# A change to a kernel

A Trainium2 kernel in raw Bass. Each change is traced through the code before it is run; then its result is given, and at the end why.

## The inputs

The reference program's inputs, by name, type and shape:

~~~text
x: float32 [8192, 16]
src: int32 [262144]
dst: int32 [262144]
edge_attr_9: float32 [262144, 9]
edge_type_8: int32 [262144]
L0_gnn_weights: int32 [3]
L0_gnn_W1: float32 [25, 64]
L0_gnn_b1: float32 [64]
L0_gnn_W2: float32 [64, 64]
L0_gnn_b2: float32 [64]
L0_gnn_W3: float32 [80, 32]
L0_gnn_b3: float32 [32]
L0_gnn_W4: float32 [32, 10]
L0_gnn_b4: float32 [10]
L1_gnn_W1: float32 [16, 64]
L1_gnn_b1: float32 [64]
L1_gnn_W2: float32 [64, 64]
L1_gnn_b2: float32 [64]
L1_gnn_W3: float32 [64, 16]
L1_gnn_b3: float32 [16]
L2_gnn_W1: float32 [8, 16, 32]
L2_gnn_root1: float32 [16, 32]
L2_gnn_b1: float32 [32]
L2_gnn_W2: float32 [8, 32, 16]
L2_gnn_root2: float32 [32, 16]
L2_gnn_b2: float32 [16]
L3_gnn_W1: float32 [64, 32]
L3_gnn_b1: float32 [64]
L3_gnn_W2: float32 [16, 64]
L3_gnn_b2: float32 [16]
~~~

## The kernel

This version passes the check below. Parts that the changes do not touch are left out, as marked.

~~~python
import concourse.bass as bass
from concourse import mybir
from contextlib import ExitStack
import numpy as np
def gnn_stack_kernel(
    nc, x, src, dst, edge_attr, edge_type, L0_weights, L0_W1, L0_b1, L0_W2, L0_b2, L0_W3, L0_b3, L0_W4, L0_b4,
    L1_W1, L1_b1, L1_W2, L1_b2, L1_W3, L1_b3, L2_W1, L2_root1, L2_b1, L2_W2, L2_root2, L2_b2,
    L3_W1T, L3_b1, L3_W2T, L3_b2, out,
):
    fp32, bf16, fp16, i32 = mybir.dt.float32, mybir.dt.bfloat16, mybir.dt.float16, mybir.dt.int32
    ALU = mybir.AluOpType
    ACT = mybir.ActivationFunctionType
    AX = mybir.AxisListType.X
    P = 128
    N, D = x.shape
    E = src.shape[0]
    EP = E // P
    NT = N // P
    R, _, D2 = L2_W1.shape
    DA = edge_attr.shape[1]
    H = L0_W1.shape[1]
    H3 = L0_W3.shape[1]
    C4 = L0_W4.shape[1]
    USERS = 8
    LAYERS = L0_weights.shape[0]
    J = 64
# ... lines 27 to 38 stand in the diff
    t_inv8 = dram("t_inv8", (N, R))
    t_xdeg = dram("t_xdeg", (N, D + 1))
    S16 = dram("S16", (E + P, D))
    S32 = dram("S32", (E + P, D2))
    S64 = dram("S64", (E + P, H))
    X8 = dram("X8", (E + N, R))
    X17 = dram("X17", (E + N, D + 1))
    idx_rel = dram("idx_rel", (E,), i32)
    hi8_d = dram("hi8_d", (E,))
    lo8_d = dram("lo8_d", (E,))
    by_src = dram("by_src", (N, D))
    srcv = src.rearrange("(p j) -> p j", p=P)
    dstv = dst.rearrange("(p j) -> p j", p=P)
    typv = edge_type.rearrange("(p j) -> p j", p=P)
    relv = idx_rel.rearrange("(p j) -> p j", p=P)
    hi8v = hi8_d.rearrange("(p j) -> p j", p=P)
    lo8v = lo8_d.rearrange("(p j) -> p j", p=P)
    attrv = edge_attr.rearrange("(p j) f -> p (j f)", p=P)
    def edge_rows(t):
# ... lines 58 to 63 stand in the diff
        return c.enter_context(nc.psum_tensor(name, shape, dt))
    class Phase(ExitStack):
        def __init__(self, tag):
            super().__init__()
            self.tag, self.sems = tag, []
        def sem(self, name):
            s = self.enter_context(nc.semaphore(f"{self.tag}_{name}"))
            self.sems.append(s)
            return s
        def sb(self, name, shape, dt=fp32):
            return sb(self, f"{self.tag}_{name}", shape, dt)
        def ps(self, name, shape, dt=fp32):
            return ps(self, f"{self.tag}_{name}", shape, dt)
# ... lines 77 to 82 left out
        def __init__(self, eng, sem, base=0):
# ... lines 84 to 92 left out
    with ctx:
        ident = sb(ctx, "ident", [P, P])
        keep = sb(ctx, "keep", [P, EP])
        wE = sb(ctx, "wE", [P, EP])
        xN = sb(ctx, "xN", [P, NT, D])
# ... lines 98 to 100 left out
        has = sb(ctx, "has", [P, NT])
        dis1 = sb(ctx, "dis1", [P, NT])
        dis3 = sb(ctx, "dis3", [P, NT])
        inv8 = sb(ctx, "inv8", [P, NT, R])
# ... lines 105 to 108 left out
        def setup():
            with Phase("su") as ph:
                d_cur = ph.sb("d_cur", [P, EP], i32)
                d_prev = ph.sb("d_prev", [P, EP], i32)
                s_src = ph.sb("s_src", [P, EP], i32)
                s_typ = ph.sb("s_typ", [P, EP], i32)
                tmpi = ph.sb("tmpi", [P, EP], i32)
                tmpj = ph.sb("tmpj", [P, EP], i32)
                hiD = ph.sb("hiD", [P, EP])
                loD = ph.sb("loD", [P, EP])
                hiS = ph.sb("hiS", [P, EP])
                loS = ph.sb("loS", [P, EP])
                hiS2 = ph.sb("hiS2", [P, EP])
                loS2 = ph.sb("loS2", [P, EP])
                d_next = ph.sb("d_next", [P, 1], i32)
                iot = ph.sb("iot", [P, 512], fp16)
# ... lines 125 to 130 stand in the diff
                ohDl = ph.sb("ohDl", [P, 4, 512], bf16)
                ohSh = ph.sb("ohSh", [P, 4, P], bf16)
                ohSl = ph.sb("ohSl", [P, 4, NT], bf16)
                psD = ph.ps("psD", [P, 512])
                psS = ph.ps("psS", [P, 512])
                psO = ph.ps("psO", [P, 512])
                ltri = ph.sb("ltri", [P, P])
                cnt8 = ph.sb("cnt8", [P, NT, R])
# ... lines 139 to 146 left out
                dummyf = ph.sb("dummyf", [P, NT])
                col = ph.sb("col", [P, 8])
                kcol = ph.sb("kcol", [P, H])
                pcol = ph.sb("pcol", [P, 1], i32)
                eq0 = ph.sb("eq0", [P, EP])
# ... lines 152 to 157 stand in the diff
                s_zf = ph.sem("zero_tile")
                s_idx = ph.sem("indices_ready")
                s_st = ph.sem("stored")
                s_key = ph.sem("keys")
                s_oh = ph.sem("onehots")
# ... lines 163 to 169 left out
                def _(sp):
                    sp.dma_start(d_cur[:, :], dstv).then_inc(s_ld, 16)
                    sp.dma_start(d_prev[:, 1:EP], dstv[:, 0:EP - 1]).then_inc(s_ld, 16)
                    sp.dma_start(d_prev[1:P, 0:1], dstv[0:P - 1, EP - 1:EP], allow_slow_non_contiguous=True).then_inc(s_ld, 16)
                    sp.wait_ge(s_v, 2)
                    sp.dma_start(d_next[0:P - 1, 0:1], dstv[1:P, 0:1], allow_slow_non_contiguous=True).then_inc(s_ld, 16)
                    sp.dma_start(s_src[:, :], srcv).then_inc(s_ld, 16)
                    sp.dma_start(s_typ[:, :], typv).then_inc(s_ld, 16)
# ... lines 178 to 184 stand in the diff
                    sp.dma_start(hi8v, hiS[:, :]).then_inc(s_st, 16)
                    sp.dma_start(lo8v, loS[:, :]).then_inc(s_st, 16)
                    sp.wait_ge(s_x, 48)
                    sp.wait_ge(s_idx, 3)
                    sp.dma_start(node_rows(t_inv8), inv8[:, :, :].rearrange("p t r -> p (t r)")).then_inc(s_st, 16)
                    sp.wait_ge(s_st, 64)
                @block.scalar
                def _(act):
                    act.wait_ge(s_zf, 1)
                    zw = zf.shape[1]
                    for buf, w in ((X8, R), (X17, D + 1)):
                        flat = buf[0:E, :].rearrange("(p j) f -> p (j f)", p=P)
                        for o in range(0, EP * w, zw):
# ... lines 198 to 204 stand in the diff
                            act.wait_ge(s_oh, i * (8 * U) + 4 * U * b + 1)
                            act.wait_ge(s_idx, 2)
                            for k, t in enumerate((hiD, loD, hiS2, loS2)):
                                act.copy(keys[:, b, k, :], t[:, bass.ds(i * (2 * U) + b * U, U)]).then_inc(s_key, 1)
                    act.wait_ge(s_z, 16 * n_zero)
# ... lines 210 to 220 left out
                                    base=-1, pattern=[[1, P]], channel_multiplier=-1).then_inc(s_cst, 1)
                    g.iota(iotf[:, :].bitcast(i32), pattern=[[1, 512]], base=0, channel_multiplier=0).then_inc(s_cst, 1)
                    g.iota(dummy[:, :], pattern=[[1, NT]], base=E, channel_multiplier=NT).then_inc(s_cst, 1)
                    g.iota(pcol[:, :], pattern=[[1, 1]], base=0, channel_multiplier=1).then_inc(s_cst, 1)
                @block.vector
# ... lines 226 to 231 stand in the diff
                    v.sem_inc(s_oh, 4 * U + 1)
                    ch(v.memset(ones[:, :], 1.0))
                    v.wait_ge(s_ld, 7 * 16)
                    v.wait_ge(s_cst, 7)
                    ch.wait()
# ... lines 237 to 244 left out
                    ch.link(v.scalar_tensor_tensor(loD[:, :], tmpi[:, :], float(R), s_typ[:, :], ALU.mult, ALU.add))
                    ch.link(v.scalar_tensor_tensor(tmpj[:, :], s_src[:, :], float(R), s_typ[:, :], ALU.mult, ALU.add))
                    v.sem_inc(s_idx, 1)
# ... lines 248 to 255 left out
                    v.sem_inc(s_idx, 1)
# ... lines 257 to 259 left out
                    ch(v.tensor_tensor(col[:, 1:2], d_cur[:, EP - 1:EP], d_next[:, :], ALU.is_equal))
                    ch(v.tensor_copy(col[:, 5:6], pcol[:, :]))
                    ch.wait()
                    ch.link(v.tensor_scalar(col[:, 2:3], col[:, 0:1], float(EP), None, ALU.is_equal))
# ... lines 264 to 266 left out
                    ch.link(v.scalar_tensor_tensor(col[:, 3:4], col[:, 5:6], float(EP), col[:, 0:1], ALU.mult, ALU.add))
# ... lines 268 to 271 left out
                    ch.link(v.tensor_tensor(col[:, 7:8], d_cur[:, EP - 1:EP], d_prev[:, 0:1], ALU.is_equal))
                    v.tensor_copy(kcol[:, :], col[:, 7:8].broadcast_to([P, H])).then_inc(s_tot, 1)
                    with v.Fori(0, EP // (2 * U)) as i:
# ... lines 275 to 284 left out
                    v.wait_ge(s_mm, EP + 5)
# ... lines 286 to 303 left out
                    v.sem_inc(s_idx, 1)
# ... lines 305 to 307 left out
                    v.sem_inc(s_sqin, 1)
# ... lines 309 to 313 left out
                def _(pe):
                    pe.wait_ge(s_v, 4)
                    pe.sem_inc(s_mm, 4)
                    pe.matmul(psD[:, :], zero[:, 0:P], zero[:, :], start=True, stop=False, skip_group_check=True)
                    pe.matmul(psS[:, 0:NT], zero[:, 0:P], zero[:, 0:NT], start=True, stop=False, skip_group_check=True)
                    with pe.Fori(0, EP // 4) as i:
# ... lines 320 to 331 left out
        def collect(tag, S, F, carry, G, is_max=False):
            with Phase(tag) as ph:
                lastT = ph.sb("lastT", [F, P])
                totT = ph.sb("totT", [F, P + 1])
                kop = ph.sb("kop", [F, P])
                tot = ph.sb("tot", [P, F])
                row = ph.sb("row", [P, F])
                psA = ph.ps("psA", [F, P])
                psB = ph.ps("psB", [P, F])
                s_t = ph.sem("transposed")
                s_v = ph.sem("vector")
                s_row = ph.sem("fix_rows")
                s_fix = ph.sem("fixed")
                s_g = ph.sem("gathered")
                block = ph.enter_context(nc.Block())
                @block.tensor
                def _(pe):
                    pe.transpose(psA[:, :], carry[:, :], ident[:, :]).then_inc(s_t, 1)
                    pe.wait_ge(s_v, 4)
                    pe.transpose(psB[:, :], totT[:, 0:P], ident[0:F, 0:F]).then_inc(s_t, 1)
                @block.vector
                def _(v):
                    ch = Chain(v, s_v)
                    if is_max:
                        ch(v.memset(totT[:, 0:1], -BIG))
                        ch(v.tensor_scalar(kop[:, :], krow[0:F, :], -1.0, BIG, ALU.add, ALU.mult))
                    else:
                        ch(v.memset(totT[:, 0:1], 0.0))
                        ch(v.tensor_copy(kop[:, :], krow[0:F, :]))
                    v.wait_ge(s_t, 1)
# ... lines 362 to 367 left out
                    v.wait_ge(s_t, 2)
                    ch.link(v.tensor_copy(tot[:, :], psB[:, :]))
                    v.wait_ge(s_row, 16)
                    ch(v.tensor_tensor(row[:, :], row[:, :], tot[:, :], ALU.max if is_max else ALU.add))
                @block.gpsimd
                def _(g):
                    g.indirect_dma_start(out=row[:, :], out_offset=None, in_=S,
                                         in_offset=bass.IndirectOffsetOnAxis(ap=fixE[:, 0:1], axis=0)).then_inc(s_row, 16)
                    g.wait_ge(s_v, 6)
                    g.indirect_dma_start(out=S, out_offset=bass.IndirectOffsetOnAxis(ap=fixE[:, 0:1], axis=0),
                                         in_=row[:, :], in_offset=None).then_inc(s_fix, 16)
                    g.wait_ge(s_fix, 16)
                    for t in range(NT):
                        g.indirect_dma_start(out=G[:, t, :], out_offset=None, in_=S,
                                             in_offset=bass.IndirectOffsetOnAxis(ap=lastE[:, t:t + 1], axis=0)).then_inc(s_g, 16)
                    g.wait_ge(s_g, 16 * NT)
            ph.close_block()
# ... lines 385 to 391 stand in the diff
                s_g = [ph.sem(f"gathered{b}") for b in range(2)]
                s_st = [ph.sem(f"stored{b}") for b in range(2)]
                s_free = ph.sem("slots_free")
                s_scan = ph.sem("scanned")
                s_v = ph.sem("vector")
# ... lines 397 to 400 left out
                @block.sync
                def _(sp):
                    sp.sem_inc(s_free, 2)
                    for b in range(2):
                        sp.dma_start(ix[:, b, :], idxv[:, b * J:(b + 1) * J]).then_inc(s_ix[b], 16)
# ... lines 406 to 412 stand in the diff
                            sp.wait_ge(s_st[b], i * 16 + 16)
                            sp.sem_inc(s_free, 1)
                            sp.dma_start(ix[:, b, :], idxv[:, bass.ds(i * (2 * J) + (2 + b) * J, J)]).then_inc(s_ix[b], 16)
                    for b in range(2):
# ... lines 417 to 423 stand in the diff
                def _(g):
                    with g.Fori(0, NC // 2) as i:
                        for b in range(2):
                            g.wait_ge(s_ix[b], i * 16 + 16)
                            g.wait_ge(s_free, i * 2 + b + 1)
                            g.sem_inc(s_turn, 1)
                            for j in range(J):
                                g.indirect_dma_start(out=G[:, b, j, :], out_offset=None, in_=table,
                                                     in_offset=bass.IndirectOffsetOnAxis(ap=ix[:, b, j:j + 1], axis=0)).then_inc(s_g[b], 16)
                @block.vector
                def _(v):
                    v.memset(carry[:, :], 0.0).then_inc(s_v, 1)
                    with v.Fori(0, NC // 2) as i:
                        for b in range(2):
                            ch = Chain(v, s_v, i * (2 * K) + K * b + 1)
                            ch.wait()
                            ch(v.tensor_scalar(kp[:, b, :], keep[:, bass.ds(i * (2 * J) + b * J, J)], 1.0, None, ALU.mult))
                            if weight is not None:
                                ch(v.tensor_scalar(wt[:, b, :], weight[:, bass.ds(i * (2 * J) + b * J, J)], 1.0, None, ALU.mult))
                            v.wait_ge(s_g[b], i * (16 * J) + 16 * J)
                            ch.wait()
                            if weight is not None:
# ... lines 446 to 462 stand in the diff
                HT = ph.sb("HT", [P, 2, 512])
                psT = [ph.ps(f"psT{b}", [P, 512]) for b in range(2)]
                psH = [ph.ps(f"psH{b}", [P, 512]) for b in range(2)]
                psM = [ph.ps(f"psM{b}", [P, 1024]) for b in range(2)]
                s_ix = [ph.sem(f"index{b}") for b in range(2)]
                s_ea = [ph.sem(f"attr{b}") for b in range(2)]
                s_g = [ph.sem(f"gathered{b}") for b in range(2)]
                s_st = [ph.sem(f"stored{b}") for b in range(2)]
                s_row = ph.sem("rows_complete")
                s_t = ph.sem("transposed")
# ... lines 473 to 481 left out
                NS = J // SUB
                rows = edge_rows(S64)
                @block.sync
                def _(sp):
                    for b in range(2):
                        sp.sem_inc(s_st[b], 16)
# ... lines 488 to 491 left out
                    for b in range(2):
                        load_index(b, slice(b * J, (b + 1) * J))
                        load_attr(b, slice(b * J * DA, (b + 1) * J * DA))
                    with sp.Fori(0, NC // 2 - 1) as i:
                        for b in range(2):
                            sp.wait_ge(s_g[b], i * (16 * J) + 16 * J)
                            load_index(b, bass.ds(i * (2 * J) + (2 + b) * J, J))
                            sp.wait_ge(s_row, i * 2 + b + 5)
                            load_attr(b, bass.ds(i * (2 * J * DA) + (2 + b) * J * DA, J * DA))
                            sp.wait_ge(s_v, i * 4 + 2 * b + 3)
                            sp.dma_start(rows[:, bass.ds(i * (2 * J * H) + b * J * H, J * H)],
                                         M[:, b, :, :].rearrange("p j f -> p (j f)")).then_inc(s_st[b], 16)
                    for b in range(2):
                        c = NC - 2 + b
                        sp.wait_ge(s_v, 2 * (c + 1) + 1)
                        sp.dma_start(rows[:, c * J * H:(c + 1) * J * H],
                                     M[:, b, :, :].rearrange("p j f -> p (j f)")).then_inc(s_st[b], 16)
                    for b in range(2):
# ... lines 510 to 537 stand in the diff
                                act.wait_ge(s_t, i * (2 * NS) + n + 1 + 2 * NS)
                                act.copy(XT[:, s % 2, :], psT[s % 2][:, :]).then_inc(s_xt, 1)
                                act.wait_ge(s_m1, i * (2 * NS) + n + 1)
                                act.wait_ge(s_m2, i * (2 * NS) + n + 1)
                                act.activation(HT[:, 0, :], psH[0][:, :], ACT.Relu).then_inc(s_h, 1)
                                act.activation(HT[:, 1, :], psH[1][:, :], ACT.Relu).then_inc(s_h, 1)
                                act.wait_ge(s_m2, i * (2 * NS) + n + 2)
                                if s == 0:
                                    act.wait_ge(s_st[b], i * 16 + 16)
# ... lines 547 to 549 left out
                def _(pe):
                    pe.sem_inc(s_t, 2 * NS)
                    pe.sem_inc(s_m2, 1)
                    with pe.Fori(0, NC // 2) as i:
                        for b in range(2):
                            pe.wait_ge(s_g[b], i * (16 * J) + 16 * J)
                            pe.wait_ge(s_row, i * 2 + b + 5)
                            for s in range(NS):
                                n = b * NS + s
                                for q in range(4):
                                    o = s * SUB + 4 * q
                                    ins = pe.transpose(psT[s % 2][:, q * P:(q + 1) * P],
                                                       G[:, b, o:o + 4, :].rearrange("p j f -> p (j f)"), ident[:, :])
                                ins.then_inc(s_t, 1)
                                pe.wait_ge(s_xt, i * (2 * NS) + n + 1)
                                pe.wait_ge(s_h, i * (4 * NS) + 2 * n + 1)
# ... lines 566 to 569 left out
                                pe.wait_ge(s_h, i * (4 * NS) + 2 * n + 3)
# ... lines 571 to 577 left out
                def _(v):
                    v.memset(carry[:, :], -BIG).then_inc(s_v, 1)
                    with v.Fori(0, NC // 2) as i:
                        for b in range(2):
# ... lines 582 to 584 left out
                            v.wait_ge(s_ev, i * (2 * NS) + NS * (b + 1))
                            ch.wait()
                            for f in range(H):
                                v.tensor_tensor_scan(M[:, b, :, f], pen[:, b, :], M[:, b, :, f], carry[:, f:f + 1],
                                                     ALU.add, ALU.max).then_inc(s_scan, 1)
                            v.wait_ge(s_scan, i * (2 * H) + H * (b + 1))
                            ch(v.tensor_copy(carry[:, :], M[:, b, J - 1, :]))
            ph.close_block()
        def node_mlp(tag, X, Fi, Y, Fo, W2, W1=None, b1=None, Hd=None):
            with Phase(tag) as ph:
# ... lines 595 to 603 left out
                s_x = ph.sem("staged")
                s_t = ph.sem("transposed")
# ... lines 606 to 615 left out
                def _(v):
                    with v.Fori(0, NG // 2) as i:
                        for b in range(2):
                            v.tensor_scalar(xs[:, b, :, :], X[:, bass.ds(i * (2 * GP) + b * GP, GP), :], 1.0, None,
                                            ALU.mult).then_inc(s_x, 1)
                            v.wait_ge(s_t, i * 2 + b + 1)
# ... lines 622 to 627 left out
                def _(act):
                    act.sem_inc(s_yo, 1)
                    with act.Fori(0, NG // 2) as i:
                        for b in range(2):
# ... lines 632 to 635 left out
                            act.sem_inc(s_turn2, 1)
                            act.copy(Y[:, bass.ds(i * (2 * GP) + b * GP, GP), :], psY[:, :, 0:Fo]).then_inc(s_yo, 1)
                @block.tensor
                def _(pe):
                    pe.sem_inc(s_y, 1)
                    with pe.Fori(0, NG // 2) as i:
                        for b in range(2):
                            pe.wait_ge(s_x, i * 2 + b + 1)
                            pe.sem_inc(s_turn, 1)
                            for t in range(GP):
                                ins = pe.transpose(psX[:, t * P:(t + 1) * P], xs[:, b, t, :], ident[:, :])
                            ins.then_inc(s_t, 1)
# ... lines 648 to 660 left out
        def over_f(t, F):
            return t.unsqueeze(2).broadcast_to([P, NT, F])
        def over_t(t, F):
            return t.unsqueeze(1).broadcast_to([P, NT, F])
        def steps(tag, body, loads=(), stores=()):
            with Phase(tag) as ph:
                s_ld = ph.sem("loaded")
                s_v = ph.sem("vector")
                s_done = ph.sem("values")
                s_st = ph.sem("stored")
                s_q = ph.sem("root_input")
                s_r = ph.sem("root")
                roots = []
                block = ph.enter_context(nc.Block())
                @block.vector
                def _(v):
                    ch = Chain(v, s_v)
                    if loads:
                        v.wait_ge(s_ld, 16 * len(loads))
                    def root(t):
                        roots.append(t)
                        v.sem_inc(s_q, 1)
                        v.wait_ge(s_r, len(roots))
                    body(v, ch, root, ph)
                    v.sem_inc(s_done, 1)
                @block.scalar
                def _(act):
                    for n, t in enumerate(roots):
                        act.wait_ge(s_q, n + 1)
                        act.activation(t, t, ACT.Sqrt).then_inc(s_r, 1)
                @block.sync
                def _(sp):
                    for o, i in loads:
                        sp.dma_start(o, i).then_inc(s_ld, 16)
                    if stores:
                        sp.wait_ge(s_done, 1)
                        for o, i in stores:
                            sp.dma_start(o, i).then_inc(s_st, 16)
                        sp.wait_ge(s_st, 16 * len(stores))
            ph.close_block()
        def norm_residual(v, ch, root, Z, m, var, sq):
# ... lines 702 to 710 left out
            ch.link(v.tensor_tensor(xN[:, :, :], Z, over_f(m, D), ALU.mult))
            ch.link(v.tensor_copy(xR[:, :, :], xN[:, :, :]))
        setup()
        flat = lambda t: t[:, :, :].rearrange("p t f -> p (t f)")
        with ExitStack() as c:
# ... lines 716 to 722 left out
            carry = sb(c, "carry0", [P, H])
            def clear(v, ch, root, ph):
                pass
            with Phase("w0") as ph:
                s_z = ph.sem("zeroed")
# ... lines 728 to 730 left out
                def _(v):
                    v.memset(W1b[:, :], 0.0).then_inc(s_z, 1)
                    v.memset(W2b[:, :], 0.0).then_inc(s_z, 1)
                @block.sync
                def _(sp):
                    sp.wait_ge(s_z, 2)
                    n = 0
                    for q in range(4):
                        o = H * (q % 2)
                        sp.dma_start(W1b[32 * q:32 * q + D + DA, o:o + H], L0_W1).then_inc(s_w, 16)
                        sp.dma_start(W1b[32 * q + D + DA:32 * q + D + DA + 1, o:o + H],
# ... lines 742 to 750 left out
            with nc.Fori(0, LAYERS) as layer:
                message_pass("mp", W1b, W2b, carry)
                with ExitStack() as cc:
                    G = sb(cc, "Gn0", [P, NT, H])
# ... lines 755 to 761 left out
                    collect("mc", S64, H, carry, G, is_max=True)
                    def aggregate(v, ch, root, ph):
                        ch(v.tensor_copy(X80[:, :, 0:D], xN[:, :, :]))
                        ch.link(v.tensor_tensor(G[:, :, :], G[:, :, :], over_t(b2n[:, :], H), ALU.add))
                        ch.link(v.scalar_tensor_tensor(X80[:, :, D:D + H], G[:, :, :], 0.0, over_f(has[:, :], H), ALU.max, ALU.mult))
                    steps("ma", aggregate)
                    node_mlp("mn", X80, D + H, Y, C4, W4s[:, :], W1=W3s[:, :], b1=b3s[:, 0:1], Hd=H3)
                    def select(v, ch, root, ph):
# ... lines 770 to 776 left out
                        ch.link(v.reciprocal(ss[:, :], ss[:, :]))
                        ch(v.tensor_copy(ynew[:, :, 0:2], Y[:, :, 0:2]))
                        ch(v.tensor_copy(ynew[:, :, C4:D], xN[:, :, 0:D - C4]))
                        ch.link(v.tensor_tensor(ynew[:, :, 2:C4].rearrange("p (g u) f -> p g u f", u=USERS),
                                                Y[:, :, 2:C4].rearrange("p (g u) f -> p g u f", u=USERS),
# ... lines 782 to 788 stand in the diff
            m = sb(c, "mn", [P, NT])
            var = sb(c, "var", [P, NT])
            ag = sb(c, "ag", [P, NT, D])
            tb = sb(c, "tb", [P, NT, D])
            carry = sb(c, "carry1", [P, D])
# ... lines 794 to 799 left out
            def masked_sum(v, ch, G, F):
                ch.link(v.tensor_tensor(G[:, :, :], G[:, :, :], over_f(has[:, :], F), ALU.mult))
            def norm0(v, ch, root, ph):
                ch.link(v.tensor_copy(zt[:, :, :], xN[:, :, :]))
                norm_residual(v, ch, root, zt[:, :, :], m[:, :], var[:, :], sq[:, :, :])
# ... lines 805 to 811 stand in the diff
                masked_sum(v, ch, ag, D)
                ch.link(v.tensor_tensor(ag[:, :, :], ag[:, :, :], tb[:, :, :], ALU.add))
                ch.link(v.tensor_tensor(ag[:, :, :], ag[:, :, :], over_f(dis1[:, :], D), ALU.mult))
            steps("a1", gather1)
            with ExitStack() as cc:
# ... lines 817 to 822 left out
                steps("s1", scale1, stores=[(node_rows(t_table64), flat(h1))])
                sum_pass("p2", t_table64, H, srcv, S64, carry64)
                collect("c2", S64, H, carry64, g2)
                def gather2(v, ch, root, ph):
                    masked_sum(v, ch, g2, H)
                    ch.link(v.tensor_tensor(g2[:, :, :], g2[:, :, :], h1[:, :, :], ALU.add))
                    ch.link(v.tensor_tensor(g2[:, :, :], g2[:, :, :], over_f(dis1[:, :], H), ALU.mult))
                steps("a2", gather2)
# ... lines 831 to 837 stand in the diff
                masked_sum(v, ch, ag, D)
                ch.link(v.tensor_tensor(ag[:, :, :], ag[:, :, :], tb[:, :, :], ALU.add))
                ch.link(v.tensor_tensor(ag[:, :, :], ag[:, :, :], over_f(dis1[:, :], D), ALU.mult))
                ch.link(v.tensor_tensor(ag[:, :, :], ag[:, :, :], over_t(b3n[:, :], D), ALU.add))
                norm_residual(v, ch, root, ag[:, :, :], m[:, :], var[:, :], sq[:, :, :])
            steps("a3", gather3)
        def spread(tag, X, buf, table, first, F):
            with Phase(tag) as ph:
# ... lines 846 to 849 left out
                def _(g):
                    for t in range(NT):
                        g.indirect_dma_start(out=buf, out_offset=bass.IndirectOffsetOnAxis(ap=firstE[:, t:t + 1], axis=0),
                                             in_=X[:, t, :], in_offset=None).then_inc(s_s, 16)
                    g.indirect_dma_start(out=first[:, :], out_offset=None, in_=table,
# ... lines 855 to 858 left out
        def edge_weights():
            with ExitStack() as c:
                first = sb(c, "first8", [P, R])
                spread("sp8", inv8, X8, t_inv8, first, R)
                rows = edge_rows(X8)
                with Phase("ew") as ph:
                    X = ph.sb("X", [P, 2, J, R])
                    ty = ph.sb("ty", [P, 2, J], i32)
                    kp = ph.sb("kp", [P, 2, J])
                    oh = ph.sb("oh", [P, J, R])
                    rel = ph.sb("rel", [P, R], i32)
                    s_x = [ph.sem(f"rows{b}") for b in range(2)]
# ... lines 871 to 877 left out
                    def _(g):
                        g.iota(rel[:, :], pattern=[[1, R]], base=0, channel_multiplier=0).then_inc(s_c, 1)
                    @block.sync
                    def _(sp):
                        def load(b, xs, ts):
                            sp.dma_start(X[:, b, :, :].rearrange("p j f -> p (j f)"), rows[:, xs]).then_inc(s_x[b], 16)
                            sp.dma_start(ty[:, b, :], typv[:, ts]).then_inc(s_ty[b], 16)
                        for b in range(2):
                            load(b, slice(b * J * R, (b + 1) * J * R), slice(b * J, (b + 1) * J))
                        with sp.Fori(0, NC // 2 - 1) as i:
                            for b in range(2):
                                sp.wait_ge(s_v, i * (2 * K) + K * (b + 1) + 1)
                                load(b, bass.ds(i * (2 * J * R) + (2 + b) * J * R, J * R), bass.ds(i * (2 * J) + (2 + b) * J, J))
                    @block.vector
                    def _(v):
                        v.wait_ge(s_c, 1)
                        v.sem_inc(s_v, 1)
                        with v.Fori(0, NC // 2) as i:
                            for b in range(2):
# ... lines 897 to 899 left out
                                ch(v.tensor_scalar(kp[:, b, :], keep[:, cols], 1.0, None, ALU.mult))
                                v.wait_ge(s_ty[b], i * 16 + 16)
                                ch(v.tensor_tensor(oh[:, :, :], ty[:, b, :].unsqueeze(2).broadcast_to([P, J, R]),
                                                   rel[:, :].unsqueeze(1).broadcast_to([P, J, R]), ALU.is_equal))
                                v.wait_ge(s_x[b], i * 16 + 16)
                                ch.wait()
                                for f in range(R):
                                    v.tensor_tensor_scan(X[:, b, :, f], kp[:, b, :], X[:, b, :, f], first[:, f:f + 1],
                                                         ALU.mult, ALU.add).then_inc(s_scan, 1)
                                v.wait_ge(s_scan, i * (2 * R) + R * (b + 1))
# ... lines 910 to 915 left out
        with ExitStack() as c:
# ... lines 917 to 919 left out
            Wr1 = sb(c, "Wr1", [D, (R + 1) * D2])
            Wr2 = sb(c, "Wr2", [D2, (R + 1) * D])
# ... lines 922 to 931 left out
            steps("w2", nothing,
                  loads=[(Wr1[:, 0:R * D2].rearrange("d (r f) -> d r f", r=R), L2_W1.rearrange("r d f -> d r f")),
                         (Wr1[:, R * D2:(R + 1) * D2], L2_root1),
                         (Wr2[:, 0:R * D].rearrange("d (r f) -> d r f", r=R), L2_W2.rearrange("r d f -> d r f")),
                         (Wr2[:, R * D:(R + 1) * D], L2_root2),
                         (b1n[:, :], bcast(L2_b1, D2)), (b2n[:, :], bcast(L2_b2, D))])
            with ExitStack() as cc:
                Y1 = sb(cc, "Y1", [P, NT, (R + 1) * D2])
                node_mlp("r1", xN, D, Y1, (R + 1) * D2, Wr1[:, :])
                def keep_root1(v, ch, root, ph):
                    ch.link(v.tensor_tensor(root1[:, :, :], Y1[:, :, R * D2:(R + 1) * D2], over_t(b1n[:, :], D2), ALU.add))
                steps("k1", keep_root1, stores=[(t_rel1.rearrange("(p t r) f -> p t (r f)", p=P, r=R), Y1[:, :, 0:R * D2])])
# ... lines 944 to 949 left out
            steps("h2", hidden2)
            with ExitStack() as cc:
                Y2 = sb(cc, "Y2", [P, NT, (R + 1) * D])
                node_mlp("r2", g32, D2, Y2, (R + 1) * D, Wr2[:, :])
                def keep_root2(v, ch, root, ph):
                    ch.link(v.tensor_tensor(root2[:, :, :], Y2[:, :, R * D:(R + 1) * D], over_t(b2n[:, :], D), ALU.add))
                steps("k2", keep_root2, stores=[(t_rel2.rearrange("(p t r) f -> p t (r f)", p=P, r=R), Y2[:, :, 0:R * D])])
# ... lines 957 to 962 left out
            steps("f2", finish2)
        B8 = 8
        NH8 = N // 8
        def sheaf_pass(tag, first, W1q, W2q, b1c, b2n, carry, acc):
            with Phase(tag) as ph:
                C = 2 * D
                ix = ph.sb("ix", [P, 2, J], i32)
                G = ph.sb("G", [P, 2, J, D + 1])
# ... lines 971 to 973 left out
                XX = ph.sb("XX", [P, 2, J, C])
                V = ph.sb("V", [P, 2, J, C])
                PR = ph.sb("PR", [P, J, C])
                Y = ph.sb("Y", [P, J, C])
# ... lines 978 to 980 left out
                kp = ph.sb("kp", [P, 2, J])
# ... lines 982 to 995 left out
                psV = ph.ps("psV", [P, SUB * C])
# ... lines 997 to 1000 left out
                s_g = [ph.sem(f"gathered{b}") for b in range(2)]
                s_st = [ph.sem(f"stored{b}") for b in range(2)]
# ... lines 1003 to 1006 left out
                s_t = ph.sem("transposed")
# ... lines 1008 to 1020 left out
                NS = J // SUB
# ... lines 1022 to 1031 left out
                def _(sp):
# ... lines 1033 to 1039 left out
                    def store(b, c):
                        sp.wait_ge(s_v, c * KM + KM + 1)
                        sp.dma_start(rows[:, bass.ds(c * (J * D), J * D)],
                                     MD[:, b, :, :].rearrange("p j f -> p (j f)")).then_inc(s_st[b], 16)
                    for b in range(2):
                        sp.sem_inc(s_st[b], 16)
# ... lines 1046 to 1048 left out
                    def turn(c, b, i):
                        sp.wait_ge(s_g[b], i * (16 * J) + 16 * J)
# ... lines 1051 to 1060 left out
                    for b in range(2):
                        sp.wait_ge(s_st[b], 16 * (NC // 2) + 16)
                @block.gpsimd
                def _(g):
                    g.iota(ihi[:, :], pattern=[[1, NH8]], base=0, channel_multiplier=0).then_inc(s_c, 1)
                    def gather(i, b):
                        g.wait_ge(s_ix[b], i * 16 + 16)
                        g.wait_ge(s_mf, i * 2 + b + 1)
                        g.sem_inc(s_turn, 1)
                        for j in range(J):
                            g.indirect_dma_start(out=G[:, b, j, :], out_offset=None, in_=t_xdeg,
                                                 in_offset=bass.IndirectOffsetOnAxis(ap=ix[:, b, j:j + 1], axis=0)).then_inc(s_g[b], 16)
# ... lines 1073 to 1076 left out
                def _(act):
                    act.sem_inc(s_vo, 1)
                    def turn(i, b):
                        c = i * 2 + b
                        act.wait_ge(s_g[b], i * (16 * J) + 16 * J)
                        act.wait_ge(s_mf, c + 1)
                        act.copy(XX[:, b, :, 0:D], G[:, b, :, 0:D]).then_inc(s_xx, 1)
                        act.wait_ge(s_xv, c * KX + KX + 1)
                        act.copy(XX[:, b, :, D:C], E1[:, b, :, 0:D]).then_inc(s_xx, 1)
                        for s in range(NS):
                            n = c * NS + s
                            act.wait_ge(s_t, n + 1)
# ... lines 1089 to 1099 left out
                def _(pe):
                    pe.sem_inc(s_m2, 2)
                    pe.sem_inc(s_sc, 2)
# ... lines 1103 to 1105 left out
                    def mlp(c, b):
                        pe.wait_ge(s_xx, c * 2 + 2)
                        for s in range(NS):
                            n = c * NS + s
# ... lines 1110 to 1112 left out
                            ins.then_inc(s_t, 1)
                            pe.wait_ge(s_xt, n + 1)
                            def first_product(q):
                                pe.matmul(psP[q % 2][:, :], W1q[C * q:C * q + C, :], XT[C * q:C * q + C, s % 2, :],
                                          start=True, stop=True).then_inc(s_m1, 1)
                            def second_product(q):
# ... lines 1119 to 1121 left out
                                for t in range(4):
                                    o = (4 * t + q) * C
                                    ins = pe.matmul(psV[:, o:o + C], PT[:, q % 2, t * P:(t + 1) * P], W2q, start=True, stop=True)
# ... lines 1125 to 1156 left out
                def _(v):
                    v.memset(zero[:, :], 0.0).then_inc(s_c, 1)
                    v.memset(carry[:, :], 0.0).then_inc(s_v, 1)
                    v.sem_inc(s_mf, 2)
                    v.sem_inc(s_xv, 1)
# ... lines 1162 to 1165 left out
                    def spread_dst(c, b, i):
                        ch = Chain(v, s_xv, c * KX + 1)
                        ch.wait()
                        ch(v.tensor_scalar(kp[:, b, :], keep[:, bass.ds(c * J, J)], 1.0, None, ALU.mult))
                        v.wait_ge(s_e1[b], i * 16 + 16)
                        ch.wait()
                        for f in range(F1):
                            v.tensor_tensor_scan(E1[:, b, :, f], kp[:, b, :], E1[:, b, :, f], first[:, f:f + 1],
# ... lines 1174 to 1180 left out
                    def messages(c, b, i):
                        ch = Chain(v, s_v, c * KM + 1)
                        v.wait_ge(s_vo, c * NS + NS + 1)
# ... lines 1184 to 1186 left out
                        ch.link(tt(Vb, Vb, b2n.unsqueeze(1).broadcast_to([P, J, C]), ALU.add))
# ... lines 1188 to 1197 left out
                        ch(tt(PR[:, :, 0:D], V[:, b, :, 0:D], Y[:, :, D:C], ALU.mult))
                        ch.link(tt(PR[:, :, D:C], V[:, b, :, D:C], Y[:, :, 0:D], ALU.mult))
# ... lines 1200 to 1202 left out
                        v.wait_ge(s_st[b], i * 16 + 16)
                        ch(tt(MS[:, :, :], Y[:, :, D:C], PR[:, :, 0:D], ALU.subtract))
                        ch.link(tt(MD[:, b, :, :], Y[:, :, 0:D], PR[:, :, D:C], ALU.subtract))
                        ch(tt(MS[:, :, :], MS[:, :, :], E1[:, b, :, D:D + 1].broadcast_to([P, J, D]), ALU.mult))
                        ch.link(tt(MD[:, b, :, :], MD[:, b, :, :], G[:, b, :, D:D + 1].broadcast_to([P, J, D]), ALU.mult))
                        v.sem_inc(s_mf, 1)
                        for f in range(D):
                            v.tensor_tensor_scan(MD[:, b, :, f], kp[:, b, :], MD[:, b, :, f], carry[:, f:f + 1],
# ... lines 1211 to 1220 left out
                        ch(v.tensor_copy(carry[:, :], MD[:, b, J - 1, :]))
# ... lines 1222 to 1251 left out
        def unfold_sums(tag, acc):
            with Phase(tag) as ph:
                t = ph.sb("t", [P, NH8])
                psX = ph.ps("psX", [P, NH8])
                s_t = ph.sem("transposed")
                s_c = ph.sem("copied")
                s_st = ph.sem("stored")
                block = ph.enter_context(nc.Block())
                @block.tensor
                def _(pe):
                    for k in range(NH8 // P):
                        pe.transpose(psX[:, k * P:(k + 1) * P], acc[:, k * P:(k + 1) * P], ident[:, :]).then_inc(s_t, 1)
                @block.vector
                def _(v):
                    v.wait_ge(s_t, NH8 // P)
                    v.tensor_copy(t[:, :], psX[:, :]).then_inc(s_c, 1)
                @block.sync
                def _(sp):
                    sp.wait_ge(s_c, 1)
                    sp.dma_start(by_src.rearrange("(k q l) f -> q k (l f)", q=P, l=8),
                                 t[:, :].rearrange("q (k w) -> q k w", w=P)).then_inc(s_st, 16)
                    sp.wait_ge(s_st, 16)
            ph.close_block()
        with ExitStack() as c:
# ... lines 1276 to 1284 left out
            carry = sb(c, "carry3", [P, D])
# ... lines 1286 to 1288 left out
            def table3(v, ch, root, ph):
                ch(v.memset(W2q[:, :], 0.0))
                ch(v.tensor_copy(xd[:, :, 0:D], xN[:, :, :]))
# ... lines 1292 to 1298 left out
            steps("t3", table3, loads=w1 + [(b1c[0:H, :], column(L3_b1)), (b1c[H:2 * H, :], column(L3_b1)),
                                            (b2n[:, 0:D], bcast(L3_b2, D)), (b2n[:, D:2 * D], bcast(L3_b2, D))],
                  stores=[(node_rows(t_xdeg), flat(xd)), (W2q[0:H, 0:D], L3_W2T), (W2q[H:2 * H, D:2 * D], L3_W2T)])
            spread("sp17", xd, X17, t_xdeg, first, D + 1)
            sheaf_pass("sh", first, W1q, W2q[:, :], b1c[:, 0:1], b2n[:, :], carry, acc)
            unfold_sums("us", acc)
            collect("c4", S16, D, carry, ag)
            def finish3(v, ch, root, ph):
# ... lines 1307 to 1309 left out
                ch.link(v.tensor_tensor(ag[:, :, :], ag[:, :, :], xN[:, :, :], ALU.add))
                ch.link(v.tensor_scalar(ag[:, :, :], ag[:, :, :], 0.0, None, ALU.max))
                norm_residual(v, ch, root, ag[:, :, :], m[:, :], var[:, :], sq[:, :, :])
            steps("f3", finish3, loads=[(flat(bs), node_rows(by_src))], stores=[(node_rows(out), flat(xN))])
# ... lines 1314 to 1319 left out
def kernel(**inputs):
# ... lines 1321 to 1326 left out
    for name in _INS:
# ... lines 1328 to 1330 left out
        args.append(nc.dram_tensor(f"in_{name}", a.shape, _mybir.dt.from_np(a.dtype), kind="ExternalInput").ap())
    args.append(nc.dram_tensor("out_x", inputs["x"].shape, _mybir.dt.float32, kind="ExternalOutput").ap())
# ... lines 1333 to 1335 left out
~~~

## The check

Each version is built for the chip and then run in the instruction-level simulator with its race detector on. The run must end, and the outputs must be finite and agree with the reference within bounds. A version can fail by a data race, a semaphore race, a deadlock, NaN or inf, wrong values, a read of memory that it has not written, or a refusal by the build. The simulator fills memory that was never written with NaN and refuses most reads of bytes that still belong to an earlier tile.

## Change 1, to the kernel above

~~~diff
--- before.py
+++ after.py
@@ -27,12 +27,15 @@
     NC = EP // J
     SUB = 16
     GP = 4
+    WR = 64
+    WM = 32
     BIG = 3.0e38
     assert P * EP == E and P * NT == N and NC % 2 == 0
     ctx = ExitStack()
     def dram(name, shape, dt=fp32):
         return nc.dram_tensor(name, shape, dt).ap()
-    t_table = dram("t_table", (N, D))
+    t_table = dram("t_table", (N, WR))
+    t_node = dram("t_node", (N, WM))
     t_table64 = dram("t_table64", (N, H))
     t_rel1 = dram("t_rel1", (N * R, D2))
     t_rel2 = dram("t_rel2", (N * R, D))
@@ -58,6 +61,8 @@
         return t[0:E, :].rearrange("(p j) f -> p (j f)", p=P)
     def node_rows(t):
         return t.rearrange("(p t) f -> p (t f)", p=P)
+    node_x = t_node.rearrange("(p t) f -> p t f", p=P)[:, :, 0:D]
+    table_x = t_table.rearrange("(p t) f -> p t f", p=P)[:, :, 0:D]
     def sb(c, name, shape, dt=fp32):
         return c.enter_context(nc.sbuf_tensor(name, shape, dt))
     def ps(c, name, shape, dt=fp32):
@@ -125,6 +130,7 @@
                 iotf = ph.sb("iotf", [P, 512])
                 zero = ph.sb("zero", [P, 512], bf16)
                 zf = ph.sb("zf", [P, 2048])
+                row1 = ph.sb("row1", [P, NT, WM])
                 U = 16
                 keys = ph.sb("keys", [P, 2, 4, U])
                 ohDh = ph.sb("ohDh", [P, 4, P], bf16)
@@ -152,6 +158,8 @@
                 wm = ph.sb("wm", [P, LAYERS], i32)
                 s_ld = ph.sem("loaded")
                 s_x = ph.sem("x")
+                s_row1 = ph.sem("constant_rows")
+                s_tab = ph.sem("table_cleared")
                 s_cst = ph.sem("constants")
                 s_v = ph.sem("vector")
                 s_z = ph.sem("zeros_stored")
@@ -178,7 +186,10 @@
                     sp.dma_start(wm[:, :], L0_weights.rearrange("(a l) -> a l", a=1).broadcast_to([P, LAYERS])).then_inc(s_ld, 16)
                     sp.dma_start(xN[:, :, :].rearrange("p t f -> p (t f)"), node_rows(x)).then_inc(s_x, 16)
                     sp.dma_start(xR[:, :, :].rearrange("p t f -> p (t f)"), node_rows(x)).then_inc(s_x, 16)
-                    sp.dma_start(t_table, x).then_inc(s_x, 16)
+                    sp.wait_ge(s_row1, 2)
+                    sp.dma_start(node_rows(t_node), row1[:, :, :].rearrange("p t f -> p (t f)")).then_inc(s_tab, 16)
+                    sp.wait_ge(s_tab, 16)
+                    sp.dma_start(t_node[:, 0:D], x).then_inc(s_x, 16)
                     sp.wait_ge(s_idx, 1)
                     sp.dma_start(relv, tmpj[:, :]).then_inc(s_st, 16)
                     sp.wait_ge(s_idx, 2)
@@ -198,7 +209,9 @@
                             act.dma_start(flat[:, o:o + zw], zf[:, :]).then_inc(s_z, 16)
                     for buf, w in ((S16, D), (S32, D2), (S64, H)):
                         act.dma_start(buf[E:E + P, :], zf[:, 0:w]).then_inc(s_z, 16)
-                    n_zero = (EP * R + EP * (D + 1)) // zw + 3
+                    for o in range(0, NT * WR, zw):
+                        act.dma_start(node_rows(t_table)[:, o:o + zw], zf[:, :]).then_inc(s_z, 16)
+                    n_zero = NT * WR // zw + (EP * R + EP * (D + 1)) // zw + 3
                     act.wait_ge(s_idx, 2)
                     with act.Fori(0, EP // (2 * U)) as i:
                         for b in range(2):
@@ -226,6 +239,9 @@
                 def _(v):
                     ch = Chain(v, s_v)
                     v.memset(zf[:, :], 0.0).then_inc(s_zf, 1)
+                    v.memset(row1[:, :, :], 0.0).then_inc(s_row1, 1)
+                    v.wait_ge(s_row1, 1)
+                    v.memset(row1[:, :, D + DA:D + DA + 1], 1.0).then_inc(s_row1, 1)
                     ch(v.memset(d_prev[0:1, 0:1], -1))
                     ch(v.memset(d_next[:, :], -1))
                     ch(v.memset(zero[:, :], 0.0))
@@ -385,7 +401,9 @@
         def sum_pass(tag, table, F, idxv, S, carry, weight=None):
             with Phase(tag) as ph:
                 ix = ph.sb("ix", [P, 2, J], i32)
-                G = ph.sb("G", [P, 2, J, F])
+                W = table.shape[1]
+                G = ph.sb("G", [P, 2, J, W])
+                C = ph.sb("C", [P, 2, J, F]) if W > F else G
                 kp = ph.sb("kp", [P, 2, J])
                 wt = ph.sb("wt", [P, 2, J])
                 s_ix = [ph.sem(f"index{b}") for b in range(2)]
@@ -406,7 +424,7 @@
                     def store(i, b):
                         sp.wait_ge(s_v, i * (2 * K) + K * (b + 1) + 1)
                         sp.dma_start(rows[:, bass.ds(i * (2 * J * F) + b * J * F, J * F)],
-                                     G[:, b, :, :].rearrange("p j f -> p (j f)")).then_inc(s_st[b], 16)
+                                     C[:, b, :, :].rearrange("p j f -> p (j f)")).then_inc(s_st[b], 16)
                     with sp.Fori(0, NC // 2 - 1) as i:
                         for b in range(2):
                             store(i, b)
@@ -417,7 +435,7 @@
                         c = NC - 2 + b
                         sp.wait_ge(s_v, K * (c + 1) + 1)
                         sp.dma_start(rows[:, c * J * F:(c + 1) * J * F],
-                                     G[:, b, :, :].rearrange("p j f -> p (j f)")).then_inc(s_st[b], 16)
+                                     C[:, b, :, :].rearrange("p j f -> p (j f)")).then_inc(s_st[b], 16)
                     for b in range(2):
                         sp.wait_ge(s_st[b], 16 * (NC // 2))
                 @block.gpsimd
@@ -446,17 +464,17 @@
                                 ch.link(v.tensor_tensor(G[:, b, :, :], G[:, b, :, :],
                                                         wt[:, b, :].unsqueeze(2).broadcast_to([P, J, F]), ALU.mult))
                             for f in range(F):
-                                v.tensor_tensor_scan(G[:, b, :, f], kp[:, b, :], G[:, b, :, f], carry[:, f:f + 1],
+                                v.tensor_tensor_scan(C[:, b, :, f], kp[:, b, :], G[:, b, :, f], carry[:, f:f + 1],
                                                      ALU.mult, ALU.add).then_inc(s_scan, 1)
                             v.wait_ge(s_scan, i * (2 * F) + F * (b + 1))
-                            ch(v.tensor_copy(carry[:, :], G[:, b, J - 1, :]))
+                            ch(v.tensor_copy(carry[:, :], C[:, b, J - 1, :]))
                             assert ch.n == K
             ph.close_block()
         def message_pass(tag, W1b, W2b, carry):
             with Phase(tag) as ph:
                 ix = ph.sb("ix", [P, 2, J], i32)
                 ea = ph.sb("ea", [P, 2, J * DA])
-                G = ph.sb("G", [P, 2, J, 32])
+                G = ph.sb("G", [P, 2, J, WM])
                 M = ph.sb("M", [P, 2, J, H])
                 pen = ph.sb("pen", [P, 2, J])
                 XT = ph.sb("XT", [P, 2, 512])
@@ -510,28 +528,22 @@
                         sp.wait_ge(s_st[b], 16 * (NC // 2) + 16)
                 @block.gpsimd
                 def _(g):
-                    for b in range(2):
-                        g.memset(G[:, b, :, :], 0.0).then_inc(s_row, 1)
-                    g.wait_ge(s_row, 2)
-                    for b in range(2):
-                        g.memset(G[:, b, :, D + DA:D + DA + 1], 1.0).then_inc(s_row, 1)
-                    g.wait_ge(s_row, 4)
                     with g.Fori(0, NC // 2) as i:
                         for b in range(2):
                             g.wait_ge(s_ix[b], i * 16 + 16)
                             g.wait_ge(s_t, i * (2 * NS) + NS * (b + 1))
                             g.sem_inc(s_turn, 1)
                             for j in range(J):
-                                g.indirect_dma_start(out=G[:, b, j, 0:D], out_offset=None, in_=t_table,
+                                g.indirect_dma_start(out=G[:, b, j, :], out_offset=None, in_=t_node,
                                                      in_offset=bass.IndirectOffsetOnAxis(ap=ix[:, b, j:j + 1], axis=0)).then_inc(s_g[b], 16)
                 @block.scalar
                 def _(act):
                     act.sem_inc(s_h, 1)
-                    act.wait_ge(s_row, 4)
+                    act.sem_inc(s_row, 4)
                     with act.Fori(0, NC // 2) as i:
                         for b in range(2):
                             act.wait_ge(s_ea[b], i * 16 + 16)
-                            act.wait_ge(s_t, i * (2 * NS) + NS * (b + 1))
+                            act.wait_ge(s_g[b], i * (16 * J) + 16 * J)
                             act.copy(G[:, b, :, D:D + DA], ea[:, b, :].rearrange("p (j f) -> p j f", f=DA)).then_inc(s_row, 1)
                             for s in range(NS):
                                 n = b * NS + s
@@ -782,7 +794,7 @@
                                                 ss[:, :].unsqueeze(2).unsqueeze(3).broadcast_to([P, NT // USERS, USERS, 8]), ALU.mult))
                         ch.wait()
                         ch.link(v.copy_predicated(flat(xN), flat(wfull), flat(ynew)))
-                    steps("ms", select, stores=[(node_rows(t_table), flat(xN))])
+                    steps("ms", select, stores=[(node_x, xN[:, :, :])])
         with ExitStack() as c:
             zt = sb(c, "zt", [P, NT, D])
             sq = sb(c, "sqn", [P, NT, D])
@@ -805,7 +817,7 @@
                 ch.link(v.tensor_tensor(tb[:, :, :], xN[:, :, :], over_f(dis1[:, :], D), ALU.mult))
             steps("n0", norm0, loads=[(W1s[:, :], L1_W1), (b1c[:, :], column(L1_b1)), (W2s[:, :], L1_W2),
                                       (b2c[:, :], column(L1_b2)), (W3t[:, :], L1_W3), (b3n[:, :], bcast(L1_b3, D))],
-                  stores=[(node_rows(t_table), flat(tb))])
+                  stores=[(table_x, tb[:, :, :])])
             sum_pass("p1", t_table, D, srcv, S16, carry)
             collect("c1", S16, D, carry, ag)
             def gather1(v, ch, root, ph):
@@ -831,7 +843,7 @@
                 node_mlp("m2", g2, H, tb, D, W3t[:, :], b1=b2c[:, 0:1])
             def scale2(v, ch, root, ph):
                 ch.link(v.tensor_tensor(tb[:, :, :], tb[:, :, :], over_f(dis1[:, :], D), ALU.mult))
-            steps("s2", scale2, stores=[(node_rows(t_table), flat(tb))])
+            steps("s2", scale2, stores=[(table_x, tb[:, :, :])])
             sum_pass("p3", t_table, D, srcv, S16, carry)
             collect("c3", S16, D, carry, ag)
             def gather3(v, ch, root, ph):
~~~

### Trace

1. Hunks in order.
 - Constants: `WR = 64`, `WM = 32`; `t_table` becomes (N, 64); new `t_node` (N, 32).
 - Views `node_x`, `table_x`: [P, NT, D] slices of the two DRAM tables.
 - Setup: SBUF `row1` [P, NT, 32]; semaphores `s_row1`, `s_tab`.
 - Setup sync: the x copy to `t_table` becomes a constant fill of `t_node`, a wait, then x into its first D columns.
 - Setup scalar: zero stores over `t_table`; `n_zero` grows.
 - Setup vector: two memsets of `row1`.
 - `sum_pass`: G is W wide; a separate C where W > F; stores, scan output and carry use C.
 - `message_pass`: Pool memsets removed; the gather takes whole `t_node` rows; ACT increments `s_row` by 4 and waits on `s_g` in place of `s_t`.
 - Stores of "ms", "n0", "s2" go through the new views.

2. Sizes. `psD` is [P, 512], the one-hots split N*R that way, and S16, S32, S64 name D=16, D2=32, H=64. `SUB*H` is 1024, which matches `psM`. With R=8 this gives N=8192, NT=64. J=64, NS=4.

3. Setup, vector against sync. Vector runs `v.memset(row1[:, :, :], 0.0).then_inc(s_row1, 1)`, then `v.wait_ge(s_row1, 1)`, then the memset of column D+DA to 1.0, raising it to 2. The overlapping writes are separated by the wait, which the Trainium skill's VectorE page requires on one engine too. Sync waits for 2 before storing. Could the two engines block each other? Vector next waits `s_ld` for 7*16, and all seven loads stand before `sp.wait_ge(s_row1, 2)`. Sync's earlier `s_v` wait for 2 needs only the d_prev and d_next memsets, which come after `row1` and before any wait on loads. No cycle.

4. `t_node` contents. The fill of [128, 2048] from `row1` raises `s_tab` by 16; `sp.wait_ge(s_tab, 16)` precedes `sp.dma_start(t_node[:, 0:D], x)`. The Trainium skill's DMA page says two DMAs on one queue are not ordered except by the completion semaphore, and that is the wait used here. `s_x` still receives three increments, so `sp.wait_ge(s_x, 48)` is met after the x copy lands. Each row is then x, zeros, 1.0 at D+DA, zeros: what the removed memsets built in SBUF.

5. `t_table` zeros. `node_rows(t_table)` is [128, 4096]; zw is 2048, so o = 0 and 2048, two DMAs, and `NT * WR // zw` is 2. The added term is exact and separate from the old floor division. ACT's last wait on `s_z` therefore covers them before setup ends. Columns 16 to 63 are written before p1 gathers 64-wide rows.

6. Does setup still fit? `row1` is 64*32*4 = 8192 bytes per partition. The total depends on unseen lines, 139 to 146 among them, so it cannot be formed. The visible tiles include twelve EP-wide ones and `eq0`, plus `keep` and `wE`. If EP were 2048 these come to about 120 KiB, with zf 8, row1 8, xN and xR 8, one-hots and small tiles about 20: near 165 of roughly 208 KiB. No evidence of overflow.

7. `message_pass`, ACT without its `s_t` wait. Can its copy into `G[:, b, :, D:D + DA]` race with old transposes or with the gather, which now writes those columns? Gather (i,b) waits `s_t` for i*8+4(b+1). PE starts it at 8.
 - Trip 0: needs 4 and 8, met at once.
 - Trip 1, b=0: needs 12, all transposes of (0,0).
 - A general trip i, b=1: needs 8i+8, all transposes of (i-1,1).
 ACT then waits `s_g[b]` for i*1024+1024, the full count of all 64 gathers, and only then copies. So transposes, gather, copy follow one another, and PE waits `s_row` before the next transposes. The transitive chain closes both hazards.

8. `s_row`. `act.sem_inc(s_row, 4)` plus the first copy makes 5, and PE's `i * 2 + b + 5` asks 5 at (0,0), 6 at (0,1), 7 at (1,0). The last chunk NC-1 asks NC+4, the final value. All increments now come from one engine in order, and the early 4 alone satisfies no wait. Sync's `load_attr` wait uses the same value, so `ea` is overwritten only after its copy.

9. Does the new ACT wait close a circle? ACT enters (1,0) after finishing (0,1). The gather for (1,0) needs transposes of (0,0), already served, and its index, loaded by sync right after `s_g[0]` of trip 0. The index for (1,1) comes after sync's store of (0,0), which needs `s_v` 3; that rests on evacuations of chunk 0, finished before ACT left it. ACT's `s_st` wait for the second trip needs that same store. Everything points to earlier chunks. Lines 566 to 569 and 571 to 577 of PE are unseen, yet the tail of ACT's chunk waits only on that chunk's PE products.

10. Removed Pool block. Its waits `s_row` 2 and 4 go with it, and ACT's wait for 4 is replaced by the increment. G's first writer is now the gather, `out=G[:, b, j, :]`, all 32 columns from a 32-column table, so no byte is read unwritten. Columns above D+DA hold zeros from `row1`.

11. `sum_pass` p1, p3: F=16, W=64. G is 2*64*64*4 = 32 KiB, C 8 KiB. p2 already holds G at 32 KiB together with g2 and h1 at 16 KiB each, so p1's 40 KiB is the lesser. p3 follows the closed inner stack.
 The scan reads G with step 64 and writes C with step 16, both SBUF fp32 with full partitions: legal strides along the free dimension.
 Could a scan overwrite C while its store is still reading? Store (0,0) completes, sync raises `s_free` to 3, gather (1,0) needs 3, and the scan of (1,0) waits on `s_g[0]` at 2048. So the store precedes the scan. Gather over G waits through the same `s_free`, after the scans and carry copy counted in `s_v`.
 Stores and the carry read only C columns the 16 scans wrote.

12. Other tables. p2 has W=H=F; `t_rel1` has D2 and `t_rel2` D columns, used at those widths with weights, so C is G and the weighted product's [P, J, F] shapes still agree.

13. New store shapes. `xN[:, :, :]` and `tb[:, :, :]` are [128, 64, 16] into DRAM with 64-byte runs, last dimension contiguous. That is 512 runs per engine at k=16, below 65,535. The x copy has 8192 runs, also 512 per engine. The 64-byte runs into `W2q[0:H, 0:D]` carry no slow flag either, so a refusal is unlikely.

14. Stale data between layers. "ms" rewrites columns 0:D of `t_node` and waits for `s_st` before the phase ends; the next `message_pass` reads them. The constant columns are untouched. "n0" and "s2" refill `table_x` before p1 and p3.

15. Weighing. No fault was found. The riskiest new access is ACT's copy into columns that the gather also writes; `act.wait_ge(s_g[b], i * (16 * J) + 16 * J)` closes it. What remains open is setup's space and unseen lines. The forecast is a pass.

Verdict before the run: it passes the check (chance of passing: 86 in 100).

### Result

The version passed the check. It also gave the right result on a Trainium2 chip.

## Why change 1 passed

A near version produced NaN or inf:

~~~text
NonfiniteError: t_table has 6144 nan elements, 75% of the runs that the gather moves
~~~

From that version to this one:

~~~diff
--- before.py
+++ after.py
@@ -210,5 +210,7 @@
                     for buf, w in ((S16, D), (S32, D2), (S64, H)):
                         act.dma_start(buf[E:E + P, :], zf[:, 0:w]).then_inc(s_z, 16)
-                    n_zero = (EP * R + EP * (D + 1)) // zw + 3
+                    for o in range(0, NT * WR, zw):
+                        act.dma_start(node_rows(t_table)[:, o:o + zw], zf[:, :]).then_inc(s_z, 16)
+                    n_zero = NT * WR // zw + (EP * R + EP * (D + 1)) // zw + 3
                     act.wait_ge(s_idx, 2)
                     with act.Fori(0, EP // (2 * U)) as i:
~~~

The easiest place to break is the padding of `t_table`. Its rows grow to `WR = 64` columns, while "n0" and "s2" store only `table_x`, the first D = 16. The gather in "p1" then moves whole rows, since `W = table.shape[1]` sizes G. What keeps this right is `act.dma_start(node_rows(t_table)[:, o:o + zw], zf[:, :])`, run for o = 0 and 2048, with `NT * WR // zw` = 2 added to `n_zero` so that `act.wait_ge(s_z, 16 * n_zero)` covers both stores.

The near version lacks exactly those stores and that term. One gather moves 128 rows of 64 elements, 8192 in all; 48 unwritten columns per row make 128 * 48 = 6144, the message's count, and 75%. The first such gather is likely in "p1"; the message names only the table.

The rule comes from the check as stated and from the message: never-written memory holds NaN, and a gather that moves it is refused. The code's scans read only f < 16, so by the code the padding reaches no result; the near version on a chip was not run.

`t_node` escapes the same fault because `row1` fills all 32 columns before x is stored, with `sp.wait_ge(s_tab, 16)` between.

The trace in hindsight. The forecast was right. Step 5 decided it: "Columns 16 to 63 are written before p1 gathers 64-wide rows", with two zero stores counted in `n_zero`. The near run confirms that this was the exposed place. Step 15 ranked ACT's copy into G as riskiest; that access is sound too, by the `s_g` wait that step 7 follows.

Step 3 overstated its source: the Trainium skill's VectorE page asks for a wait where one instruction reads what the one before it wrote, and says nothing of two overlapping writes; the conclusion stands. No other false step was found. Step 6 supposed EP = 2048 and left the space total open; step 9 rested partly on unseen PE lines, step 12 on the unseen weighted passes. The pass settles the space and the build questions, including the 64-byte runs of step 13. The chip gave the right result as well.

To carry over. When a table's rows are widened and a gather moves whole rows, check that every padding column is written before the first gather, even if later instructions read only the narrow part, and that the completion count includes the added stores.
